# A change to a kernel

A Trainium2 kernel in raw Bass. Each change is traced through the code before it is run; then its result is given, and at the end why.

## The inputs

From the reference program:

~~~python
kernel_name = 'mk_flamingo_gated_d1_seqx_r4_ed6da2'
~~~

The reference program's inputs, by name, type and shape:

~~~text
x: float32 [8, 512, 512]
ctx_2048: float32 [8, 1601, 512]
g_xattn: float32 [1]
g_ffn: float32 [1]
L0_xattn_wq: float32 [512, 512]
L0_xattn_bq: float32 [512]
L0_xattn_wkv: float32 [1024, 512]
L0_xattn_bkv: float32 [1024]
L0_xattn_wp: float32 [512, 512]
L0_xattn_bp: float32 [512]
L0_ffn_gate_w: float32 [32, 512]
L0_ffn_gate_bias: float32 [32]
L0_ffn_w1: float32 [32, 512, 256]
L0_ffn_w2: float32 [32, 256, 512]
L0_ffn_w3: float32 [32, 512, 256]
L0_ffn_shared_gate: float32 [512, 512]
L0_ffn_shared_up: float32 [512, 512]
L0_ffn_shared_down: float32 [512, 512]
~~~

## The kernel

This version passes the check below. Parts that the changes do not touch are left out, as marked.

~~~python
from contextlib import ExitStack
import concourse.bass as bass
from concourse import mybir
FP32, FP16, BF16, I32, U32 = (mybir.dt.float32, mybir.dt.float16, mybir.dt.bfloat16,
                              mybir.dt.int32, mybir.dt.uint32)
ALU = mybir.AluOpType
ACT = mybir.ActivationFunctionType
X_AXIS = mybir.AxisListType.X
B, N, D = 8, 512, 512
M = 1601
HEADS, DH = 16, 32
P = 128
TT = N // P
DC = D // P
KT = (M + P - 1) // P
GROUPS, GH = 4, 4
# ... lines 17 to 22 stand in the diff
KSPLIT = 3 * DH
SCALE = 1.0 / float(DH) ** 0.5
EPS = 1e-5
ROUND = 12582912.0
CT_SLOTS = 3
SBANKS, NBANKS, HALVES = 2, 4, 3
POOL_STEPS = [kt for kt in range(KT) if kt not in (4, 8, KT - 1)]
FIRST_SUMS = 4
MAX_STEPS = range(3, KT - 1)
# ... lines 32 to 41 stand in the diff
DMA = 16
def rows(t):
    return min(P, M - t * P)
def group(b, g):
    return b * GROUPS + g
def step_of(b, g, kt):
    return group(b, g) * KT + kt
def adds_before(s):
    return (s // KT) * len(POOL_STEPS) + POOL_STEPS.index(s % KT)
# ... lines 51 to 57 stand in the diff
    return [("oT", b, g), ("sumT", b, g)]
def lead_tiles(b, g, kt):
# ... lines 60 to 72 stand in the diff
        if kt == KT - 1:
            tiles += [("maxT", nb, ng)]
    if g == 0 and b:
        tiles += [("v", b, t) for t in V_AT if V_AT[t] == kt]
        tiles += head_tiles(b - 1, GROUPS - 1) if kt == 2 else []
        tiles += [("oiT", b - 1, c) for c in range(DC)] if kt == O_TURN else []
        tiles += [("y", b - 1, t) for t in range(TT) if min(Y_AT + t, KT - 1) == kt]
    if g == 1 and kt == LATE_HEADS:
        tiles += head_tiles(b, 0)
    if g >= 2 and kt == 2:
        tiles += head_tiles(b, g - 1)
    if g == 2 and b + 1 < B:
        tiles += [("ctxT", b + 1, t) for t in range(KT) if CTX_AT[t] == kt]
# ... lines 86 to 90 left out
def first_tiles():
    order = []
# ... lines 93 to 100 left out
def ffn_tiles(f):
    order = gate_tiles(f)
# ... lines 103 to 110 left out
class Ring:
    def __init__(self):
        order = [("setup", name, c) for name in ("wqT", "wpT", "wkT", "wvT") for c in range(DC)]
        order += [("setup", "gateT"), ("setup", "swp")]
        order += first_tiles()
        for at in steps():
            order += lead_tiles(*at) + fill_tiles(*at)
        order += head_tiles(B - 1, GROUPS - 1) + [("hT", 0, c) for c in range(DC)] + [("logits", 0)]
        for f in range(B):
            order += ffn_tiles(f)
        order += [("hgT", 0)]
# ... lines 122 to 134 stand in the diff
        self.k = 0
    def mark(self, instruction):
        self.k += 1
        instruction.then_inc(self.sem, 1)
    def value(self):
        return self.k
    def settle(self):
        self.engine.wait_ge(self.sem, self.value())
    def carry_wait(self):
        self.engine.sem_inc(self.wait_carrier, 1)
def build(nc, x, ctx_in, g_xattn, g_ffn, wq, bq, wkv, bkv, wp, bp, gate_w, gate_bias, w1, w2, w3,
# ... lines 146 to 148 left out
    h_scr = nc.dram_tensor("h_rows", [TOK + CAP, D], FP32).ap()
    h_v = h_scr[0:TOK, :].rearrange("(b t p) d -> b p t d", p=P, t=TT)
    x1_scr = nc.dram_tensor("x1_rows", [TOK, D], FP32).ap()
    x1_v = x1_scr.rearrange("(b t p) d -> b p t d", p=P, t=TT)
    slot_scr = nc.dram_tensor("slot_rows", [CAP * E, 2], FP32).ap()
    slot_v = slot_scr.rearrange("(c e) w -> c e w", e=E)
# ... lines 155 to 161 stand in the diff
        def sb(name, shape, dt):
            return ctx.enter_context(nc.sbuf_tensor(name, shape, dt))
        def sem(name):
            return ctx.enter_context(nc.semaphore(name))
        ident = sb("ident", [P, P], FP32)
        identb = sb("identb", [P, P], BF16)
        tri = sb("tri", [P, P], BF16)
        onesb = sb("onesb", [P, P], BF16)
# ... lines 170 to 175 stand in the diff
        wkv_lo = sb("wkv_lo", [P, 2, DC, D], FP16)
        gateT = sb("gateT", [P, DC, E], FP32)
# ... lines 178 to 186 left out
        xin = sb("xin", [P, TT, D], FP32)
        work = sb("work", [P, TT, D], FP32)
        q_int = sb("q_int", [P, TT, D], BF16)
        qT_int = sb("qT_int", [P, DC, N], BF16)
        oT_int = sb("oT_int", [P, DC, N], BF16)
        stats = sb("stats", [P, TT, 6], FP32)
# ... lines 193 to 198 stand in the diff
        so = sb("so", [P, TT], FP32)
        sx_row = sb("sx_row", [P, N], FP32)
        ctx_raw = sb("ctx_raw", [P, CT_SLOTS, D], FP32)
        ctx_hi_flat = sb("ctx_hi", [P, DC * M], FP16)
        ctx_hi = ctx_hi_flat[:, :].rearrange("p (c m) -> p c m", c=DC)
        ctx_lo_flat = sb("ctx_lo", [P, DC * M], FP16)
# ... lines 205 to 208 left out
        q_hi = sb("q_hi", [P, N], FP16)
# ... lines 210 to 213 left out
        k_stack = k_flat[0:KSPLIT + 1, :].rearrange("p (r j m) -> p r j m", r=2, j=GH)
        q_stack = sb("q_stack", [KSPLIT + 1, 2, GH, N], FP16)
        piece_max = sb("piece_max", [P, GH * TT, PIECES], FP32)
        row_max = sb("row_max", [P, GH * TT], FP32)
        max_row = sb("max_row", [GH * TT, P], FP16)
# ... lines 219 to 268 left out
        e_y = [p_sb[:, 4 + u, :] for u in range(2)]
        e_act = p_sb[:, 6, :].rearrange("p (u f n) -> p u f n", u=2, f=FC)
# ... lines 271 to 277 stand in the diff
        small_in = sem("small_in")
        raw_w_in = [sem(f"raw_w_in{i}") for i in range(2)]
# ... lines 280 to 283 left out
        bank_full = [sem(f"bank_full{i}") for i in range(NBANKS)]
        bank_free = [sem(f"bank_free{i}") for i in range(NBANKS)]
        dve_step = sem("dve_step")
        pool_step = sem("pool_step")
# ... lines 288 to 293 stand in the diff
        ctx_raw_in = [sem(f"ctx_raw_in{i}") for i in range(CT_SLOTS)]
        x_var_ready = sem("x_var_ready")
# ... lines 296 to 301 stand in the diff
        k_hi_ready = sem("k_hi_ready")
        x_biased = sem("x_biased")
        q_split = sem("q_split")
# ... lines 305 to 311 stand in the diff
        probs_used = sem("probs_used")
        probs_added = sem("probs_added")
# ... lines 314 to 316 left out
        h_ready = sem("h_ready")
# ... lines 318 to 334 left out
        e_act_ready = sem("e_act_ready")
        e_y_ready = sem("e_y_ready")
# ... lines 337 to 347 stand in the diff
        def _(sp):
            w_v = {"wq": wq.rearrange("(r p) d -> p r d", p=P), "wp": wp.rearrange("(r p) d -> p r d", p=P),
# ... lines 350 to 353 left out
            for dst, src in ((bq_col, bq), (bk_col, bkv[0:D])):
                sp.dma_start(dst[:, :], src.rearrange("(r p) -> p r", p=P), allow_slow_non_contiguous=True).then_inc(small_in, DMA)
            for dst, src in ((bp_row, bp), (bv_row, bkv[D:2 * D]), (gbias, gate_bias)):
                sp.dma_start(dst[:, :], src.rearrange("(o n) -> o n", o=1).to_broadcast([P, src.shape[0]])
# ... lines 358 to 370 left out
            def context_in(b, t):
# ... lines 372 to 381 stand in the diff
                sp.wait_ge(q_split, group(b, g) + 1)
                for j in heads:
                    src = slice(j * DH, (j + 1) * DH)
                    for k, part in enumerate((q_hi, q_hi, q_lo)):
                        sp.dma_start(q_stack[k * DH:(k + 1) * DH, g % 2, j, :], part[src, :]).then_inc(stack_in[j], DMA)
            def stack_keys(b, g, heads):
                wait_read(sp, "k", b, g, PIECES - 1)
                for j in heads:
                    src = slice(j * DH, (j + 1) * DH)
# ... lines 391 to 397 stand in the diff
                else:
                    stack_queries(b, g, range(GH))
                    for j in range(GH):
# ... lines 401 to 416 stand in the diff
            maxima_turned(0, 0)
# ... lines 418 to 424 stand in the diff
                        stacks(nb, ng)
# ... lines 426 to 432 stand in the diff
                        for t in range(CT_SLOTS):
                            context_in(b + 1, t)
                    if g == 2 and b + 1 < B:
                        for t in range(CT_SLOTS, KT):
                            context_in(b + 1, t)
                    if nb < B:
                        maxima_turned(nb, ng)
# ... lines 440 to 452 stand in the diff
            for wt, src in ((sg, shared_gate), (su, shared_up), (sd, shared_down)):
                sp.dma_start(wt[:, :, :], src.rearrange("(c p) n -> p c n", p=P)).then_inc(shared_in, DMA)
# ... lines 455 to 472 left out
            sp.wait_ge(slots_written, B * TT * TOPK * DMA)
# ... lines 474 to 490 stand in the diff
                for c in range(DC):
                    ps = open_tile("setup", name, c)[:, :].bitcast(BF16)
                    for r in range(4):
                        last = nc.tensor.transpose(ps[:, r * P:(r + 1) * P], q_int[:, r, c * P:(c + 1) * P], identb[:, :])
                    close(last, "setup", name, c)
            for w, name in enumerate(("wkT", "wvT")):
                pe.wait_ge(raw_w_in[w], 2 * DMA)
                for c in range(DC):
                    ps = open_tile("setup", name, c)
# ... lines 500 to 517 left out
            def tile(key):
                kind, b = key[0], key[1]
                if kind == "ctxT":
                    t = key[2]
                    w = rows(t)
                    uses = -(-(KT - t % CT_SLOTS) // CT_SLOTS)
                    pe.wait_ge(ctx_raw_in[t % CT_SLOTS], (b * uses + t // CT_SLOTS + 1) * DMA)
                    ps = open_tile(*key)
                    for c in range(DC):
                        last = nc.tensor.transpose(ps[:, c * P:c * P + w], ctx_raw[0:w, t % CT_SLOTS, c * P:(c + 1) * P],
                                                   ident[0:w, 0:w])
                elif kind == "v":
                    t = key[2]
                    w = rows(t)
                    wait_read(pe, "ctxT", b, t)
                    ps = open_tile(*key)
                    n = 0
                    for a, wt in ((ctx_hi, wkv_hi), (ctx_lo, wkv_hi), (ctx_hi, wkv_lo)):
                        for c in range(DC):
                            last = nc.tensor.matmul(ps[0:w, :], a[:, c, t * P:t * P + w], wt[:, 1, c, :],
# ... lines 538 to 544 stand in the diff
                    ps = open_tile(*key)
# ... lines 546 to 548 left out
                elif kind == "q":
# ... lines 550 to 552 left out
                    ps = open_tile(*key)
# ... lines 554 to 556 left out
                elif kind == "k":
                    g, i = key[2:]
                    at, w = PIECE_AT[i], PIECE[i]
                    if i == 0:
                        wait_read(pe, "ctxT", b, KT - 1)
                    ps = open_tile(*key)
                    n = 0
                    for a, wt in ((ctx_hi, wkv_hi), (ctx_lo, wkv_hi), (ctx_hi, wkv_lo)):
                        for c in range(DC):
                            last = nc.tensor.matmul(ps[:, 0:w], wt[:, 0, c, g * P:(g + 1) * P], a[:, c, at:at + w],
                                                    start=(n == 0), stop=(n == 3 * DC - 1))
                            n += 1
                elif kind == "max":
# ... lines 570 to 579 stand in the diff
                    last = nc.tensor.transpose(ps[0:GH * TT, 0:P], row_max[:, :], ident[:, :])
                elif kind == "oT":
                    pe.wait_ge(heads_copied, group(b, key[2]) + 1)
                    ps = open_tile(*key)
                    for t in range(TT):
                        last = nc.tensor.transpose(ps[:, t * P:(t + 1) * P], oT_sb[:, t * P:(t + 1) * P], ident[:, :])
                elif kind == "sumT":
                    pe.wait_ge(sums_copied, group(b, key[2]) + 1)
                    ps = open_tile(*key)
                    for t in range(TT):
# ... lines 590 to 596 stand in the diff
                    t = key[2]
                    for c in range(DC):
                        wait_read(pe, "oiT", b, c)
                    ps = open_tile(*key)
# ... lines 601 to 603 left out
                elif kind == "hT":
                    c = key[2]
                    pe.wait_ge(h_back, (b + 1) * DMA)
                    ps = open_tile(*key)
# ... lines 608 to 642 left out
            def scores_of(s, g, j):
                kt = s % KT
                w = rows(kt)
                if kt == 0 and j == 0:
                    pe.wait_ge(max_in, (s // KT + 1) * DMA)
                if s * GH + j >= SBANKS:
                    pe.wait_ge(probs_ready, s * GH + j - SBANKS + 1)
                nc.tensor.matmul(s_ps[j % SBANKS][0:w, :], k_stack[:, g % 2, j, kt * P:kt * P + w],
                                 q_stack[:, g % 2, j, :], start=True, stop=True).then_inc(scores_ready, 1)
# ... lines 652 to 717 left out
            for e in range(E):
# ... lines 719 to 731 left out
                ps = open_tile("ey", e)
# ... lines 733 to 735 left out
                close(last, "ey", e)
# ... lines 737 to 742 stand in the diff
                for c in range(DC):
                    ps = full(act, "setup", name, c)[:, :].bitcast(BF16)
                    nc.scalar.copy(dst[:, c, :], ps[:, 0:D]).then_inc(free_of("setup", name, c), 1)
            for w, name in enumerate(("wkT", "wvT")):
                for c in range(DC):
                    ps = full(act, "setup", name, c)
                    nc.scalar.copy(wkv_hi[:, w, c, :], ps[:, :]).then_inc(w_hi_ready, 1)
            ps = full(act, "setup", "gateT")
            nc.scalar.copy(gateT[:, :, :].rearrange("p c e -> p (c e)"), ps[:, 0:DC * E]).then_inc(free_of("setup", "gateT"), 1)
# ... lines 752 to 757 stand in the diff
                    t = key[2]
                    w = rows(t)
                    ps = full(act, *key)
                    nc.scalar.copy(ctx_hi[:, :, t * P:t * P + w],
                                   ps[:, :].rearrange("p (c m) -> p c m", c=DC)[:, :, 0:w]).then_inc(ctx_hi_ready, 1)
                elif kind == "k":
                    g, i = key[2:]
                    at, w = PIECE_AT[i], PIECE[i]
                    if i == 0 and group(b, g):
                        for j in range(GH):
                            act.wait_ge(stack_in[j], group(b, g) * 6 * DMA)
                    ps = full(act, *key)
                    nc.scalar.activation(k_hi[:, at:at + w], ps[:, 0:w], ACT.Identity,
                                         bias=bk_col[:, g:g + 1]).then_inc(k_hi_ready, 1)
                elif kind == "maxT":
                    ps = full(act, *key)
                    nc.scalar.mul(max_row[:, :], ps[0:GH * TT, 0:P], -1.0).then_inc(max_row_ready, 1)
                    act.wait_ge(max_row_ready, group(b, key[2]) + 1)
                    act.sem_inc(free_of(*key), 1)
                elif kind == "xT":
                    ps = full(act, *key)[:, :].bitcast(BF16)
                    nc.scalar.copy(qT_int[:, key[2], :], ps[:, 0:N]).then_inc(free_of(*key), 1)
                elif kind == "sx":
                    ps = full(act, *key)
                    nc.scalar.copy(sx_row[:, :], ps[:, :]).then_inc(free_of(*key), 1)
                elif kind == "oiT":
                    ps = full(act, *key)[:, :].bitcast(BF16)
                    nc.scalar.copy(oT_int[:, key[2], :], ps[:, 0:N]).then_inc(free_of(*key), 1)
                elif kind == "hT":
                    ps = full(act, *key)
                    nc.scalar.copy(hT[:, key[2], :], ps[:, :]).then_inc(free_of(*key), 1)
                elif kind == "logits":
# ... lines 790 to 792 left out
                    nc.scalar.activation(scores[:, :, :].rearrange("p t e -> p (t e)"), ps[:, 0:TT * E],
                                         ACT.Sigmoid).then_inc(free_of(*key), 1)
# ... lines 795 to 800 left out
            def exp_of(s, j):
                kt = s % KT
                w, slot = rows(kt), s % HALVES
                before = s - HALVES
                if before >= 0 and j == 0:
                    act.wait_ge(probs_used, before + 1)
                if before >= 0 and before % KT in POOL_STEPS:
                    act.wait_ge(probs_added, adds_before(before) * GH + j + 1)
# ... lines 809 to 813 left out
            def copy_sums(n):
                act.wait_ge(acc_summed, n + 1)
# ... lines 816 to 823 stand in the diff
                if kt == 0 and s:
# ... lines 825 to 827 left out
                for j in range(GH):
                    exp_of(s, j)
                    for key in fill[len(fill) * j // GH:len(fill) * (j + 1) // GH]:
# ... lines 831 to 849 stand in the diff
                               ).then_inc(free_of("hgT", e), 1)
            copy_rows(0)
            for e in range(E):
                ps = full(act, "eg", e)
# ... lines 854 to 857 left out
        def _(dve):
# ... lines 859 to 867 left out
            def quantise_rows(src, tiles):
                for t in tiles:
                    step.mark(V.tensor_scalar(src[:, t, :], src[:, t, :], inv[:, t:t + 1], 127.0, ALU.mult, ALU.min))
                step.settle()
                for t in tiles:
                    step.mark(V.tensor_scalar(src[:, t, :], src[:, t, :], -127.0, ROUND, ALU.max, ALU.add))
                step.settle()
                for t in tiles:
                    last = V.tensor_scalar(q_int[:, t, :], src[:, t, :], ROUND, None, ALU.subtract)
                    if t < TT - 1:
                        step.mark(last)
                return last
            def quantise(src, scale_out):
# ... lines 881 to 886 stand in the diff
                dve.wait_ge(raw_w_in[w], DMA)
                if w:
                    for c in range(DC):
                        full(dve, "setup", "wqT", c)
                quantise(probs[:, w], scale).then_inc(w_int_ready, 1)
            for w, name in enumerate(("wkT", "wvT")):
                for c in range(DC):
                    ps = full(dve, "setup", name, c)
                    dve.wait_ge(w_hi_ready, w * DC + c + 1)
                    V.tensor_tensor(wkv_lo[:, w, c, :], ps[:, :], wkv_hi[:, w, c, :], ALU.subtract
                                    ).then_inc(free_of("setup", name, c), 1)
            dve.wait_ge(tanh_ready, 1)
            dve.wait_ge(rows_init, 3 * DMA)
            ps = full(dve, "setup", "swp")
            V.tensor_scalar(swp_row[:, :], ps[:, :], tanhs[:, 0:1], None, ALU.mult).then_inc(free_of("setup", "swp"), 1)
            step.mark(V.tensor_scalar(bq_col[:, :], bq_col[:, :], SCALE, None, ALU.mult))
            V.tensor_scalar(bp_row[:, :], bp_row[:, :], tanhs[:, 0:1], None, ALU.mult).then_inc(row_consts_ready, 1)
            def variances(ready):
                for t in range(TT):
                    step.mark(V.bn_stats(stats[:, t, :], xin[:, t, :]))
                step.settle()
                for t in range(TT):
                    last = V.bn_aggr(mv[:, t, :], stats[:, t, :])
# ... lines 910 to 961 stand in the diff
                    t = key[2]
                    w = rows(t)
                    dve.wait_ge(ctx_hi_ready, b * KT + t + 1)
                    ps = r_ps[ring.bank(*key)]
                    V.tensor_tensor(ctx_lo[:, :, t * P:t * P + w],
                                    ps[:, :].rearrange("p (c m) -> p c m", c=DC)[:, :, 0:w],
                                    ctx_hi[:, :, t * P:t * P + w], ALU.subtract).then_inc(free_of(*key), 1)
                elif kind == "v":
                    t = key[2]
                    w = rows(t)
                    ps = full(dve, *key)
                    V.tensor_tensor(v_sb[0:w, t, :], ps[0:w, :], bv_row[0:w, :], ALU.add).then_inc(free_of(*key), 1)
                elif kind == "q":
# ... lines 975 to 977 left out
                    if group(b, g):
                        for j in range(GH):
                            dve.wait_ge(stack_in[j], group(b, g) * 6 * DMA)
                    ps = full(dve, *key)
                    V.scalar_tensor_tensor(out=qf[:, :], in0=ps[:, :], scalar=swq[:, g:g + 1], in1=sx_row[:, :],
                                           op0=ALU.mult, op1=ALU.mult).then_inc(free_of(*key), 1)
                    wait_read(dve, *key)
                    step.mark(V.tensor_scalar(qf[:, :], qf[:, :], SCALE, bq_col[:, g:g + 1], ALU.mult, ALU.add))
                    step.settle()
                    step.mark(V.tensor_copy(q_hi[:, :], qf[:, :]))
                    step.settle()
                    V.tensor_tensor(q_lo[:, :], qf[:, :], q_hi[:, :], ALU.subtract).then_inc(q_split, 1)
                elif kind == "k":
                    g, i = key[2:]
                    at, w = PIECE_AT[i], PIECE[i]
                    dve.wait_ge(k_hi_ready, group(b, g) * PIECES + i + 1)
                    V.scalar_tensor_tensor(out=k_lo[:, at:at + w], in0=r_ps[ring.bank(*key)][:, 0:w], scalar=bk_col[:, g:g + 1],
                                           in1=k_hi[:, at:at + w], op0=ALU.add, op1=ALU.subtract
# ... lines 996 to 1004 stand in the diff
                    heads_out(b, key[2])
                elif kind == "y":
# ... lines 1007 to 1009 left out
                    ps = full(dve, *key)
                    V.scalar_tensor_tensor(out=work[:, t, :], in0=ps[:, :], scalar=so[:, t:t + 1], in1=swp_row[:, :],
                                           op0=ALU.mult, op1=ALU.mult).then_inc(free_of(*key), 1)
                    wait_read(dve, *key)
                    step.mark(V.tensor_tensor(xin[:, t, :], xin[:, t, :], work[:, t, :], ALU.add))
            def heads_out(b, g):
# ... lines 1016 to 1019 left out
                V.reciprocal(rsum[:, :, :].rearrange("p t j -> p (t j)"), pss[:, 0:TT * GH]
                             ).then_inc(free_of("sumT", b, g), 1)
                wait_read(dve, "sumT", b, g)
                for t in range(TT):
                    last = V.tensor_tensor(
                        work[:, t, g * P:(g + 1) * P].rearrange("p (j d) -> p j d", j=GH),
                        po[:, t * P:(t + 1) * P].rearrange("p (j d) -> p j d", j=GH),
                        rsum[:, t, :].unsqueeze(2).to_broadcast([P, GH, DH]), ALU.mult)
                    if t < TT - 1:
                        step.mark(last)
                last.then_inc(free_of("oT", b, g), 1)
                wait_read(dve, "oT", b, g)
# ... lines 1032 to 1038 stand in the diff
                if g == 2 and b + 1 < B:
                    x_part(b + 1, kt)
                if g == 0 and b:
                    o_part(b - 1, kt)
# ... lines 1043 to 1049 stand in the diff
                                          gbias[:, :].unsqueeze(1).to_broadcast([P, TT, E]), ALU.add))
                step.settle()
# ... lines 1052 to 1055 left out
                step.settle()
                step.mark(V.tensor_tensor(gsum[:, :, 0:EGROUPS], top8[:, :, :, 0], top8[:, :, :, 1], ALU.add))
                step.settle()
# ... lines 1059 to 1088 left out
            def expert_masks():
# ... lines 1090 to 1095 left out
                with nc.allow_low_precision("counts of 0 and 1") if hasattr(nc, "allow_low_precision") else ExitStack():
                    V.tensor_reduce(out=chosen[:, :, :], in_=onehot[:, :, :, :].rearrange("p t k e -> p t e k"),
                                    op=ALU.add, axis=X_AXIS).then_inc(chosen_ready, 1)
# ... lines 1099 to 1102 left out
                dve.sem_inc(scores_read, 1)
# ... lines 1104 to 1116 left out
            def swiglu(c):
# ... lines 1118 to 1120 left out
                V.tensor_tensor(gsil[:, :], pg[:, :], sig[:, :], ALU.mult).then_inc(free_of("gate", f, c), 1)
# ... lines 1122 to 1125 left out
                V.tensor_tensor(actT[:, c, :], pu[:, :], gsil[:, :], ALU.mult).then_inc(act_ready, 1)
                dve.wait_ge(act_ready, n)
                dve.sem_inc(free_of("up", f, c), 1)
            def add_shared(t):
                ps = full(dve, "down", f, t)
                x1 = x1_in[f % 2]
                V.scalar_tensor_tensor(out=x1[:, t, :], in0=ps[:, :], scalar=tanhs[:, 1:2], in1=x1[:, t, :],
                                       op0=ALU.mult, op1=ALU.add).then_inc(free_of("down", f, t), 1)
            for f in range(B):
                for c, part in enumerate((scores_in_groups, best_groups_and_experts, expert_masks, expert_weights)):
                    swiglu(c)
                    part()
# ... lines 1138 to 1144 stand in the diff
                                carry[:, :].unsqueeze(1).to_broadcast([P, TT, E]), ALU.add).then_inc(free_of("cum", f), 1)
                wait_read(dve, "cum", f)
                ps = full(dve, "total", f)
                V.tensor_tensor(carry[:, :], ps[:, 0:E], carry[:, :], ALU.add).then_inc(free_of("total", f), 1)
                dve.wait_ge(x1_back, (f + 1) * DMA)
                for t in range(TT):
                    step.mark(V.tensor_tensor(picked[:, t, :, :], onehot[:, t, :, :],
                                              cum[:, t, :].unsqueeze(1).to_broadcast([P, TOPK, E]), ALU.mult))
                step.settle()
# ... lines 1154 to 1168 left out
                dve.sem_inc(out_ready, 1)
            for e in range(E):
# ... lines 1171 to 1173 left out
                V.tensor_tensor(e_gsil[:, :], pg[:, 0:FC * P], e_sig[:, :], ALU.mult).then_inc(free_of("eg", e), 1)
# ... lines 1175 to 1179 left out
                dve.sem_inc(free_of("eu", e), 1)
# ... lines 1181 to 1188 left out
                dve.sem_inc(free_of("ey", e), 1)
        @block.gpsimd
        def _(pool):
# ... lines 1192 to 1207 left out
            pool.sem_inc(consts_ready, 1)
            pool.sem_inc(payload_free, 1)
# ... lines 1210 to 1240 left out
            for f in range(B):
# ... lines 1242 to 1256 left out
                pool.sem_inc(payload_free, 1)
            pool.wait_ge(h_out, B * DMA)
            pool.wait_ge(out_written, B * DMA)
# ... lines 1260 to 1266 stand in the diff
                                     bounds_check=TOK + CAP - 1, oob_is_err=True).then_inc(e_rows_in[e % UN], DMA)
            def add_rows(e):
# ... lines 1269 to 1307 left out
~~~

## The check

Each version is built for the chip and then run in the instruction-level simulator with its race detector on. The run must end, and the outputs must be finite and agree with the reference within bounds. A version can fail by a data race, a semaphore race, a deadlock, NaN or inf, wrong values, a read of memory that it has not written, or a refusal by the build. The simulator fills memory that was never written with NaN and refuses most reads of bytes that still belong to an earlier tile.

## Change 1, to the kernel above

~~~diff
--- before.py
+++ after.py
@@ -17,6 +17,9 @@
 PIECES = 4
 PIECE = [M // PIECES + (1 if i < M % PIECES else 0) for i in range(PIECES)]
 PIECE_AT = [sum(PIECE[:i]) for i in range(PIECES)]
+PAIRS = PIECES // 2
+MAX_WIDE = [max(PIECE[2 * i:2 * i + 2]) for i in range(PAIRS)]
+MAX_AT = [(PIECE_AT[2 * i], PIECE_AT[2 * i + 1] + PIECE[2 * i + 1] - MAX_WIDE[i]) for i in range(PAIRS)]
 E, TOPK, EGROUPS, EPG, CAP, F, FS = 32, 4, 4, 8, 128, 256, 512
 TOK = B * N
 FSC, FC = FS // P, F // P
@@ -32,10 +35,11 @@
 V_AHEAD = 6
 V_AT = {6: 1, 7: 2, 8: 4, 9: 5, 10: 7, 11: 8, 12: 10}
 CTX_AT = [2, 2, 3, 3, 4, 5, 6, 7, 8, 9, 10, 11, 12]
-X_STATS, X_STD, X_NORM, X_SCALE, X_QUANT = 2, 3, 4, 6, 7
-O_SCALE, O_QUANT, O_TURN, Y_AT = 3, 4, 9, 10
-H_STATS, H_STD, H_NORM, LATE_HEADS = 0, 1, 2, 10
-VAR_AT = 5
+X_STATS, X_STD, X_RSTD, X_NORM, X_SCALE, X_ROUND, X_CLIP, X_INT = 1, 2, 3, (4, 5), 6, (7, 8), (8, 9), (10, 11)
+O_SCALE, O_ROUND, O_CLIP, O_INT, O_TURN, Y_AT = 3, (4, 5), (5, 6), (7, 8), 9, 10
+H_STATS, H_STD, H_RSTD, H_NORM, LATE_HEADS = 0, 1, 2, (3, 4), 10
+HALF_TILES = (range(TT // 2), range(TT // 2, TT))
+FIRST_X = 1
 UN = 4
 AHEAD = UN - 1
 HALF = D // 2
@@ -51,7 +55,7 @@
 def key_tiles(b, g):
     return [("k", b, g, i) for i in range(PIECES)]
 def max_tiles(b, g):
-    return [("max", b, g, j, qt, i) for j in range(GH) for qt in range(TT) for i in range(PIECES)]
+    return [("max", b, g, j, qt, i) for j in range(GH) for qt in range(TT) for i in range(PAIRS)]
 def x_tiles(b):
     return [("xT", b, c) for c in range(DC)] + [("sx", b)]
 def head_tiles(b, g):
@@ -60,13 +64,13 @@
     nb, ng = (b, g + 1) if g + 1 < GROUPS else (b + 1, 0)
     if kt or nb == B:
         return []
-    return (x_tiles(nb) if ng == 0 else [("q", nb, ng)]) + key_tiles(nb, ng)[0:2]
+    return (x_tiles(nb) if ng == 0 else []) + [("q", nb, ng)] + key_tiles(nb, ng)[0:2]
 def fill_tiles(b, g, kt):
     nb, ng = (b, g + 1) if g + 1 < GROUPS else (b + 1, 0)
     tiles = []
     if nb < B:
         if kt == 1:
-            tiles += key_tiles(nb, ng)[2:4] + ([("q", nb, ng)] if ng == 0 else [])
+            tiles += key_tiles(nb, ng)[2:4]
         if kt in MAX_STEPS:
             every, at = max_tiles(nb, ng), kt - MAX_STEPS[0]
             tiles += every[len(every) * at // len(MAX_STEPS):len(every) * (at + 1) // len(MAX_STEPS)]
@@ -122,13 +126,24 @@
         for e in range(E):
             order += [("eg", e), ("eu", e)] + ([("hgT", e + 1)] if e + 1 < E else []) + [("ey", e)]
         assert len(set(order)) == len(order)
-        self.n = {key: i for i, key in enumerate(order)}
+        self.banks, self.count, self.before = {}, {}, {}
+        uses, held, at = [0] * NBANKS, [None] * NBANKS, 0
+        for key in order:
+            wide = 2 if key[0] == "max" else 1
+            at += at % wide
+            banks = [(at + i) % NBANKS for i in range(wide)]
+            at += wide
+            uses[banks[-1]] += 1
+            self.banks[key], self.count[key] = banks, uses[banks[-1]]
+            self.before[key] = sorted({held[k] for k in banks if held[k]})
+            for k in banks:
+                held[k] = (banks[-1], uses[banks[-1]])
     def bank(self, *key):
-        return self.n[key] % NBANKS
-    def uses_before(self, *key):
-        return self.n[key] // NBANKS
+        return self.banks[key][0]
+    def signal(self, *key):
+        return self.banks[key][-1]
     def done(self, *key):
-        return self.n[key] // NBANKS + 1
+        return self.count[key]
 class Steps:
     def __init__(self, engine, sem, wait_carrier=None):
         self.engine, self.sem, self.wait_carrier = engine, sem, wait_carrier
@@ -155,7 +170,6 @@
     w1_v = w1.rearrange("e (c p) f -> e p c f", p=P)
     w3_v = w3.rearrange("e (c p) f -> e p c f", p=P)
     w2_v = w2.rearrange("e (c p) d -> e p c d", p=P)
-    max_scr = nc.dram_tensor("max_rows", [2, GH * TT, P], FP16).ap()
     ring = Ring()
     ctx = ExitStack()
     with ctx:
@@ -170,6 +184,7 @@
         ones = sb("ones", [P, DH], FP32)
         lane = sb("lane", [P, E], FP32)
         eps = sb("eps", [P, 1], FP32)
+        rounder = sb("rounder", [P, 2], FP32)
         wqT = sb("wqT", [P, DC, D], BF16)
         wpT = sb("wpT", [P, DC, D], BF16)
         wkv_hi = sb("wkv_hi", [P, 2, DC, D], FP16)
@@ -193,6 +208,7 @@
         mv = sb("mv", [P, TT, 2], FP32)
         std = sb("std", [P, TT], FP32)
         rstd = sb("rstd", [P, TT], FP32)
+        shift = sb("shift", [P, TT], FP32)
         amax = sb("amax", [P, TT], FP32)
         sx = sb("sx", [P, TT], FP32)
         inv = sb("inv", [P, TT], FP32)
@@ -271,7 +287,8 @@
         e_sig, e_gsil = p_sb[:, 7, 0:FC * P], p_sb[:, 7, FC * P:2 * FC * P]
         e_slots = slot_init
         s_ps = [ctx.enter_context(nc.psum_tensor(f"s_ps{j}", [P, 512], FP32)) for j in range(SBANKS)]
-        r_ps = [ctx.enter_context(nc.psum_tensor(f"r_ps{i}", [P, 512], FP32)) for i in range(NBANKS)]
+        r_all = ctx.enter_context(nc.psum_tensor("r_all", [P, NBANKS, 512], FP32))
+        r_ps = [r_all[:, i, :] for i in range(NBANKS)]
         o_ps = ctx.enter_context(nc.psum_tensor("o_ps", [P, 512], FP32))
         sum_ps = ctx.enter_context(nc.psum_tensor("sum_ps", [P, 512], FP32))
         consts_ready = sem("consts_ready")
@@ -288,6 +305,7 @@
         dve_wait_carrier = sem("dve_wait_carrier")
         pool_wait_carrier = sem("pool_wait_carrier")
         tanh_ready = sem("tanh_ready")
+        rounder_ready = sem("rounder_ready")
         w_hi_ready = sem("w_hi_ready")
         x_in = sem("x_in")
         x_again = sem("x_again")
@@ -296,6 +314,15 @@
         x_std_ready = sem("x_std_ready")
         h_var_ready = sem("h_var_ready")
         h_std_ready = sem("h_std_ready")
+        x_rstd_ready = sem("x_rstd_ready")
+        h_rstd_ready = sem("h_rstd_ready")
+        x_normed = sem("x_normed")
+        x_inv_ready = sem("x_inv_ready")
+        o_inv_ready = sem("o_inv_ready")
+        x_rounded = sem("x_rounded")
+        o_rounded = sem("o_rounded")
+        x_clipped = sem("x_clipped")
+        o_clipped = sem("o_clipped")
         x_quantised = sem("x_quantised")
         o_quantised = sem("o_quantised")
         ctx_hi_ready = sem("ctx_hi_ready")
@@ -305,7 +332,6 @@
         stack_in = [sem(f"stack_in{j}") for j in range(GH)]
         row_max_ready = sem("row_max_ready")
         max_row_ready = sem("max_row_ready")
-        max_out = sem("max_out")
         max_in = sem("max_in")
         scores_ready = sem("scores_ready")
         probs_ready = sem("probs_ready")
@@ -337,11 +363,10 @@
         rows_added = [sem(f"rows_added{h}") for h in range(2)]
         block = ctx.enter_context(nc.Block())
         def full(eng, *key):
-            k = ring.bank(*key)
-            eng.wait_ge(bank_full[k], ring.done(*key))
-            return r_ps[k]
+            eng.wait_ge(bank_full[ring.signal(*key)], ring.done(*key))
+            return r_ps[ring.bank(*key)]
         def free_of(*key):
-            return bank_free[ring.bank(*key)]
+            return bank_free[ring.signal(*key)]
         def wait_read(eng, *key):
             eng.wait_ge(free_of(*key), ring.done(*key))
         @block.sync
@@ -372,10 +397,10 @@
                 last = (b, t - CT_SLOTS) if t >= CT_SLOTS else (b - 1, t - CT_SLOTS + KT - (KT % CT_SLOTS))
                 if t >= CT_SLOTS:
                     key = ("ctxT", b, t - CT_SLOTS)
-                    sp.wait_ge(bank_full[ring.bank(*key)], ring.done(*key))
+                    sp.wait_ge(bank_full[ring.signal(*key)], ring.done(*key))
                 elif b:
                     key = ("ctxT", b - 1, max(u for u in range(KT) if u % CT_SLOTS == t))
-                    sp.wait_ge(bank_full[ring.bank(*key)], ring.done(*key))
+                    sp.wait_ge(bank_full[ring.signal(*key)], ring.done(*key))
                 sp.dma_start(ctx_raw[0:rows(t), t % CT_SLOTS, :], ctx_in[b, t * P:t * P + rows(t), :]
                              ).then_inc(ctx_raw_in[t % CT_SLOTS], DMA)
             def stack_queries(b, g, heads):
@@ -391,7 +416,7 @@
                     for k, part in enumerate((k_hi, k_lo, k_hi)):
                         sp.dma_start(k_stack[k * DH:(k + 1) * DH, g % 2, j, :], part[src, :]).then_inc(stack_in[j], DMA)
             def stacks(b, g):
-                if g == 0:
+                if (b, g) == (0, 0):
                     stack_keys(b, g, range(GH))
                     for j in range(GH):
                         stack_queries(b, g, [j])
@@ -401,16 +426,14 @@
                         stack_keys(b, g, [j])
             def maxima_turned(b, g):
                 sp.wait_ge(max_row_ready, group(b, g) + 1)
-                sp.dma_start(max_scr[g % 2], max_row[:, :]).then_inc(max_out, DMA)
-                sp.wait_ge(max_out, (group(b, g) + 1) * DMA)
                 sp.dma_start(q_stack[KSPLIT:KSPLIT + 1, g % 2, :, :].rearrange("o j n -> o (j n)"),
-                             max_scr[g % 2].rearrange("(o a) n -> o (a n)", o=1)).then_inc(max_in, DMA)
+                             max_row[:, :]).then_inc(max_in, DMA)
             def rows_out(b):
-                sp.wait_ge(h_ready, b + 1)
+                sp.wait_ge(h_ready, (b + 1) * TT)
                 sp.dma_start(h_v[b], work[:, :, :]).then_inc(h_out, DMA)
                 sp.dma_start(x1_v[b], xin[:, :, :]).then_inc(x1_out, DMA)
             for t in range(KT):
-                if t == CT_SLOTS:
+                if t == 1:
                     sp.dma_start(xin[:, :, :], x_v[0]).then_inc(x_in, DMA)
                 context_in(0, t)
             stacks(0, 0)
@@ -418,7 +441,7 @@
             for b in range(B):
                 for g in range(GROUPS):
                     if g == 0 and b:
-                        sp.wait_ge(x_quantised, b + 1)
+                        sp.wait_ge(x_quantised, (b + 1) * TT)
                         sp.dma_start(xin[:, :, :], x_v[b - 1]).then_inc(x_again, DMA)
                     nb, ng = (b, g + 1) if g + 1 < GROUPS else (b + 1, 0)
                     if nb < B:
@@ -426,7 +449,7 @@
                     if g == 1 and b:
                         rows_out(b - 1)
                     if g == 1 and b + 1 < B:
-                        sp.wait_ge(x_quantised, b + 1)
+                        sp.wait_ge(x_quantised, (b + 1) * TT)
                         if b:
                             sp.wait_ge(x1_out, b * DMA)
                         sp.dma_start(xin[:, :, :], x_v[b + 1]).then_inc(x_in, DMA)
@@ -440,13 +463,13 @@
             def ffn_in(f):
                 if f >= 2:
                     key = ("hT", f - 2, DC - 1)
-                    sp.wait_ge(bank_full[ring.bank(*key)], ring.done(*key))
+                    sp.wait_ge(bank_full[ring.signal(*key)], ring.done(*key))
                     sp.wait_ge(out_written, (f - 1) * DMA)
                 sp.wait_ge(h_out, (f + 1) * DMA)
                 sp.wait_ge(x1_out, (f + 1) * DMA)
                 sp.dma_start(h_in[f % 2], h_v[f]).then_inc(h_back, DMA)
                 sp.dma_start(x1_in[f % 2], x1_v[f]).then_inc(x1_back, DMA)
-            sp.wait_ge(x_quantised, B)
+            sp.wait_ge(x_quantised, B * TT)
             sp.dma_start(xin[:, :, :], x_v[B - 1]).then_inc(x_again, DMA)
             sp.wait_ge(acc_summed, B * GROUPS)
             ffn_in(0)
@@ -474,17 +497,16 @@
             sp.dma_start(e_slots[:, :, :], slot_v).then_inc(e_slots_in, DMA)
             for e in range(UN, E):
                 key = ("ey", e - UN)
-                sp.wait_ge(bank_full[ring.bank(*key)], ring.done(*key))
+                sp.wait_ge(bank_full[ring.signal(*key)], ring.done(*key))
                 expert_weights_in(e)
         @block.tensor
         def _(pe):
             def open_tile(*key):
-                k = ring.bank(*key)
-                if ring.uses_before(*key):
-                    pe.wait_ge(bank_free[k], ring.uses_before(*key))
-                return r_ps[k]
+                for k, count in ring.before[key]:
+                    pe.wait_ge(bank_free[k], count)
+                return r_ps[ring.bank(*key)]
             def close(last, *key):
-                last.then_inc(bank_full[ring.bank(*key)], 1)
+                last.then_inc(bank_full[ring.signal(*key)], 1)
             pe.wait_ge(consts_ready, 1)
             for w, name in enumerate(("wqT", "wpT")):
                 pe.wait_ge(w_int_ready, w + 1)
@@ -538,7 +560,7 @@
                                                     start=(n == 0), stop=(n == 3 * DC - 1))
                             n += 1
                 elif kind == "xT":
-                    pe.wait_ge(x_quantised, b + 1)
+                    pe.wait_ge(x_quantised, (b + 1) * TT)
                     int_transposes(*key)
                     return
                 elif kind == "sx":
@@ -570,10 +592,11 @@
                     g, j, qt, i = key[2:]
                     if (qt, i) == (0, 0):
                         pe.wait_ge(stack_in[j], (group(b, g) + 1) * 6 * DMA)
-                    at, w = PIECE_AT[i], PIECE[i]
-                    ps = open_tile(*key)
-                    last = nc.tensor.matmul(ps[:, 0:w], q_stack[0:KSPLIT, g % 2, j, qt * P:(qt + 1) * P],
-                                            k_stack[0:KSPLIT, g % 2, j, at:at + w], start=True, stop=True)
+                    w = MAX_WIDE[i]
+                    open_tile(*key)
+                    for ps, at in zip(r_ps[ring.bank(*key):], MAX_AT[i]):
+                        last = nc.tensor.matmul(ps[:, 0:w], q_stack[0:KSPLIT, g % 2, j, qt * P:(qt + 1) * P],
+                                                k_stack[0:KSPLIT, g % 2, j, at:at + w], start=True, stop=True)
                 elif kind == "maxT":
                     pe.wait_ge(row_max_ready, group(b, key[2]) + 1)
                     ps = open_tile(*key)
@@ -590,7 +613,7 @@
                         last = nc.tensor.matmul(ps[:, t * GH:(t + 1) * GH], sum_sb[:, t * P:(t + 1) * P],
                                                 ident[:, ::DH], start=True, stop=True)
                 elif kind == "oiT":
-                    pe.wait_ge(o_quantised, b + 1)
+                    pe.wait_ge(o_quantised, (b + 1) * TT)
                     int_transposes(*key)
                     return
                 elif kind == "y":
@@ -737,6 +760,7 @@
         @block.scalar
         def _(act):
             act.wait_ge(small_in, 8 * DMA)
+            act.wait_ge(rounder_ready, 1)
             nc.scalar.activation(tanhs[:, :], tanhs[:, :], ACT.Tanh).then_inc(tanh_ready, 1)
             for w, name in enumerate(("wqT", "wpT")):
                 dst = (wqT, wpT)[w]
@@ -752,6 +776,42 @@
             def deviations(ready, count, done):
                 act.wait_ge(ready, count)
                 nc.scalar.activation(std[:, :], mv[:, :, 1], ACT.Sqrt, bias=eps[:, :]).then_inc(done, 1)
+            def normalised(dst, tiles, ready, count, done):
+                act.wait_ge(ready, count)
+                for t in tiles:
+                    nc.scalar.activation(dst[:, t, :], xin[:, t, :], ACT.Identity, scale=rstd[:, t:t + 1],
+                                         bias=shift[:, t:t + 1]).then_inc(done, 1)
+            def rounded(src, tiles, ready, count, done):
+                act.wait_ge(ready, count)
+                for t in tiles:
+                    nc.scalar.activation(src[:, t, :], src[:, t, :], ACT.Identity, scale=inv[:, t:t + 1],
+                                         bias=rounder[:, 0:1]).then_inc(done, 1)
+            def integers(src, tiles, ready, count, done):
+                for t in tiles:
+                    act.wait_ge(ready, count + t + 1)
+                    nc.scalar.activation(q_int[:, t, :], src[:, t, :], ACT.Identity, bias=rounder[:, 1:2]).then_inc(done, 1)
+            def x_part(b, at):
+                if at == X_STD:
+                    deviations(x_var_ready, b + 1, x_std_ready)
+                for half, tiles in enumerate(HALF_TILES):
+                    if at == X_NORM[half]:
+                        normalised(xin, tiles, x_rstd_ready, b + 1, x_normed)
+                    if at == X_ROUND[half]:
+                        rounded(xin, tiles, x_inv_ready, b + 1, x_rounded)
+                    if at == X_INT[half]:
+                        integers(xin, tiles, x_clipped, b * TT, x_quantised)
+            def o_part(b, at):
+                for half, tiles in enumerate(HALF_TILES):
+                    if at == O_ROUND[half]:
+                        rounded(work, tiles, o_inv_ready, b + 1, o_rounded)
+                    if at == O_INT[half]:
+                        integers(work, tiles, o_clipped, b * TT, o_quantised)
+            def h_part(b, at):
+                if at == H_STD:
+                    deviations(h_var_ready, b + 1, h_std_ready)
+                for half, tiles in enumerate(HALF_TILES):
+                    if at == H_NORM[half]:
+                        normalised(work, tiles, h_rstd_ready, b + 1, h_ready)
             def tile(key):
                 kind, b = key[0], key[1]
                 if kind == "ctxT":
@@ -816,8 +876,8 @@
                 nc.scalar.copy(sum_sb[:, :], sum_ps[:, :]).then_inc(sums_copied, 1)
             for key in first_tiles():
                 tile(key)
-                if key == ("ctxT", 0, VAR_AT):
-                    deviations(x_var_ready, 1, x_std_ready)
+                if key[0] == "ctxT":
+                    x_part(0, key[2] - FIRST_X)
             for b, g, kt in steps():
                 s = step_of(b, g, kt)
                 fill = fill_tiles(b, g, kt)
@@ -831,19 +891,24 @@
                         tile(key)
                 if kt == 0 and s:
                     copy_sums(s // KT - 1)
-                if g == 2 and kt == X_STD and b + 1 < B:
-                    deviations(x_var_ready, b + 2, x_std_ready)
-                if g == 1 and kt == H_STD and b:
-                    deviations(h_var_ready, b, h_std_ready)
+                if g == 2 and b + 1 < B:
+                    x_part(b + 1, kt)
+                if g == 0 and b:
+                    o_part(b - 1, kt)
+                if g == 1 and b:
+                    h_part(b - 1, kt)
             copy_heads(B * GROUPS - 1)
             copy_sums(B * GROUPS - 1)
             for key in [("hT", 0, c) for c in range(DC)] + [("logits", 0)]:
                 tile(key)
+            for at in O_ROUND + O_INT:
+                o_part(B - 1, at)
             for f in range(B):
                 for key in ffn_tiles(f):
                     tile(key)
                     if key == ("y", B - 1, TT - 1):
-                        deviations(h_var_ready, B, h_std_ready)
+                        for at in (H_STD,) + H_NORM:
+                            h_part(B - 1, at)
             def copy_rows(e):
                 ps = full(act, "hgT", e)
                 nc.scalar.copy(e_rowsT[:, e % 2, :, :].rearrange("p c n -> p (c n)"), ps[:, :]
@@ -881,6 +946,8 @@
                 row_scales(src, scale_out)
                 return quantise_rows(src, range(TT))
             step.mark(V.memset(carry[:, :], 0.0))
+            step.mark(V.memset(rounder[:, 0:1], ROUND))
+            V.memset(rounder[:, 1:2], -ROUND).then_inc(rounder_ready, 1)
             step.mark(V.memset(gsum[:, :, :], -3.0e38))
             step.mark(V.memset(k_stack[KSPLIT:KSPLIT + 1, :, :, :], 1.0))
             for w, scale in enumerate((swq, swp)):
@@ -910,52 +977,40 @@
                     if t < TT - 1:
                         step.mark(last)
                 last.then_inc(ready, 1)
-            def inverse_std(done, n):
+            def inverse_std(done, n, ready):
                 dve.wait_ge(done, n)
                 step.mark(V.reciprocal(rstd[:, :], std[:, :]))
                 step.settle()
-            def normalised(dst, t):
-                return V.tensor_scalar(dst[:, t, :], xin[:, t, :], mv[:, t, 0:1], rstd[:, t:t + 1],
-                                       ALU.subtract, ALU.mult)
+                V.scalar_tensor_tensor(out=shift[:, :], in0=mv[:, :, 0], scalar=-1.0, in1=rstd[:, :],
+                                       op0=ALU.mult, op1=ALU.mult).then_inc(ready, 1)
+            def clip_rows(src, tiles, ready, count, done):
+                for t in tiles:
+                    dve.wait_ge(ready, count + t + 1)
+                    V.tensor_scalar(src[:, t, :], src[:, t, :], ROUND + 127.0, ROUND - 127.0, ALU.min, ALU.max).then_inc(done, 1)
             def x_part(b, at):
                 if at == X_STATS:
                     dve.wait_ge(x_in, (b + 1) * DMA)
                     variances(x_var_ready)
-                elif at == X_NORM:
-                    inverse_std(x_std_ready, b + 1)
-                    for t in range(TT // 2):
-                        step.mark(normalised(xin, t))
-                elif at == X_NORM + 1:
-                    for t in range(TT // 2, TT):
-                        step.mark(normalised(xin, t))
-                    step.settle()
+                elif at == X_RSTD:
+                    inverse_std(x_std_ready, b + 1, x_rstd_ready)
                 elif at == X_SCALE:
+                    dve.wait_ge(x_normed, (b + 1) * TT)
                     row_scales(xin, sx)
-                elif X_QUANT <= at < X_QUANT + TT:
-                    last = quantise_rows(xin, [at - X_QUANT])
-                    if at - X_QUANT == TT - 1:
-                        last.then_inc(x_quantised, 1)
+                    dve.sem_inc(x_inv_ready, 1)
+                elif at in X_CLIP:
+                    clip_rows(xin, HALF_TILES[X_CLIP.index(at)], x_rounded, b * TT, x_clipped)
             def o_part(b, at):
                 if at == O_SCALE:
                     row_scales(work, so)
-                elif O_QUANT <= at < O_QUANT + TT:
-                    last = quantise_rows(work, [at - O_QUANT])
-                    if at - O_QUANT == TT - 1:
-                        last.then_inc(o_quantised, 1)
+                    dve.sem_inc(o_inv_ready, 1)
+                elif at in O_CLIP:
+                    clip_rows(work, HALF_TILES[O_CLIP.index(at)], o_rounded, b * TT, o_clipped)
             def h_part(b, at):
                 if at == H_STATS:
                     step.settle()
                     variances(h_var_ready)
-                elif at == H_NORM:
-                    inverse_std(h_std_ready, b + 1)
-                    for t in range(TT // 2):
-                        step.mark(normalised(work, t))
-                elif at == H_NORM + 1:
-                    for t in range(TT // 2, TT):
-                        last = normalised(work, t)
-                        if t < TT - 1:
-                            step.mark(last)
-                    last.then_inc(h_ready, 1)
+                elif at == H_RSTD:
+                    inverse_std(h_std_ready, b + 1, h_rstd_ready)
             def tile(key):
                 kind, b = key[0], key[1]
                 if kind == "ctxT":
@@ -996,9 +1051,11 @@
                                            ).then_inc(free_of(*key), 1)
                 elif kind == "max":
                     g, j, qt, i = key[2:]
-                    ps = full(dve, *key)
-                    V.reduce_max(piece_max[:, j * TT + qt, i:i + 1], ps[:, 0:PIECE[i]], X_AXIS).then_inc(free_of(*key), 1)
-                    if (j, qt, i) == (GH - 1, TT - 1, PIECES - 1):
+                    full(dve, *key)
+                    k = ring.bank(*key)
+                    V.reduce_max(piece_max[:, j * TT + qt, 2 * i:2 * i + 2], r_all[:, k:k + 2, 0:MAX_WIDE[i]], X_AXIS
+                                 ).then_inc(free_of(*key), 1)
+                    if (j, qt, i) == (GH - 1, TT - 1, PAIRS - 1):
                         wait_read(dve, *key)
                         V.reduce_max(row_max[:, :], piece_max[:, :, :], X_AXIS).then_inc(row_max_ready, 1)
                 elif kind == "sumT":
@@ -1032,7 +1089,7 @@
             for key in first_tiles():
                 tile(key)
                 if key[0] == "ctxT":
-                    x_part(0, X_STATS if key[2] == VAR_AT - 1 else key[2] - VAR_AT - 1 + X_NORM if key[2] > VAR_AT else -1)
+                    x_part(0, key[2] - FIRST_X)
             for b, g, kt in steps():
                 for key in lead_tiles(b, g, kt) + fill_tiles(b, g, kt):
                     tile(key)
@@ -1043,7 +1100,8 @@
                 if g == 1 and b:
                     h_part(b - 1, kt)
             heads_out(B - 1, GROUPS - 1)
-            quantise(work, so).then_inc(o_quantised, 1)
+            for at in (O_SCALE,) + O_CLIP:
+                o_part(B - 1, at)
             def scores_in_groups():
                 wait_read(dve, "logits", f)
                 step.mark(V.tensor_tensor(biased[:, :, :], scores[:, :, :],
@@ -1138,7 +1196,7 @@
                 if f == 0:
                     for t in range(TT):
                         tile(("y", B - 1, t))
-                    for at in (H_STATS, H_NORM, H_NORM + 1):
+                    for at in (H_STATS, H_RSTD):
                         h_part(B - 1, at)
                 ps = full(dve, "cum", f)
                 V.tensor_tensor(cum[:, :, :], ps[:, 0:TT * E].rearrange("p (t e) -> p t e", t=TT),
@@ -1260,7 +1318,7 @@
             pool.wait_ge(e_slots_in, DMA)
             def gather(e):
                 key = ("ey", e - UN) if e >= UN else ("down", B - 1, TT - 1)
-                pool.wait_ge(bank_full[ring.bank(*key)], ring.done(*key))
+                pool.wait_ge(bank_full[ring.signal(*key)], ring.done(*key))
                 step.carry_wait()
                 G.indirect_dma_start(out=e_rows[e % UN][:, :], out_offset=None, in_=h_scr,
                                      in_offset=bass.IndirectOffsetOnAxis(ap=e_slots[:, e, 0:1].bitcast(I32), axis=0),
~~~

### Trace

1. The diff, in order.
- Constants: PAIRS, MAX_WIDE and MAX_AT; new X/O/H schedules.
- Tile lists: `("q", nb, 0)` moves from fill kt 1 to lead kt 0; max tiles go from 64 to 32 a group.
- Ring: banks, signal, count and before replace n.
- `max_scr` and `max_out` go; `rounder`, `shift` and ten semaphores come; the r_ps banks become slices of `r_all`.
- SP: stack order for (b>0, 0), a direct max_row DMA, counts times TT, an earlier x load.
- PE: open_tile waits on `before`; two matmuls for each max tile.
- ACT: normalise, round and integer stages.
- DVE: rounder memsets, shift, clip_rows, paired reduce_max, new tails.
- Pool: signal in gather.

2. Max pieces. M = 1601 gives PIECE = [401, 400, 400, 400] and PIECE_AT = [0, 401, 801, 1201]. MAX_WIDE = [401, 400]; MAX_AT = ((0, 400), (801, 1201)). The pair covers 0..400 and 400..800, then 801..1200 and 1201..1600. Column 400 is seen twice, which is harmless to a maximum. Each matmul writes at most 401 fp32, within one bank. The reduce reads [P, 2, w] and writes piece_max columns 2i:2i+2; with i = 0, 1 all four columns are written. No unwritten PSUM column is read.

3. Ring. `at += at % wide` starts a wide tile at bank 0 or 2, so the slice k:k+2 stays in range and `zip(r_ps[bank:], ...)` gives exactly two banks. The signal is bank 1 or 3. Trial: narrow in 0 (sem 0, count 1), narrow in 1 (sem 1, count 1), wide over 2,3 (sem 3), wide over 0,1: before = {(0,1),(1,1)}, own count (1,2). The next narrow in 0 waits (1,2) and has count 2 on sem 0. Can an increment of bank_free[0] come early? Its opening waits for the wide tile, whose opening waited for sem 0 at 1, so increments are chained. Bank 1 is only ever held with signal 1. A skipped bank keeps its `held` entry, so its next user still waits for the true last tile. PE closes on the second matmul, and the Trainium skill's TensorE page states that matmuls complete in program order. This closes both bank races and ambiguous counts.

4. max_row DMA. Source [16, 128] is ordered (j·TT+qt, n) and the target is 4·512 = 2048 values of partition 96 in order (j, n): same element order. The shapes differ while counts agree; the printed lines do not settle whether the builder objects. No partition step is hidden in a later dim, since the source steps in dim 0. Overwrite of max_row: PE's `wait_ge(max_in, (s // KT + 1) * DMA)` at kt 0 of a group precedes its maxT tile for the next group at kt 12, and ACT waits for that tile. So the read of max_row has landed before the next write. The target row of parity (n+1)%2 was last read by group n-1's scores, before PE's maxT for n+1. Closed by the queue and max_row_ready. Removing max_out loses only the wait for the removed DRAM hop.

5. q in lead. At (b, 3, 0) the lead is xT×4, sx, q, k, k. q needs qT_int and sx_row, made earlier in the same list. q_hi is reused after `stack_in[j] >= group*6*DMA`, which belongs to the group already stacked. SP now sends queries, then keys, matching q_split before the kt 1 keys. For (0,0) the old order stays. No cycle appears.

6. Steady x pipeline, at g = 2: DVE stats 1, ACT std 2, DVE rstd and shift 3, ACT norm 4,5, DVE scale 6, ACT round 7,8, DVE clip 8,9, ACT int 10,11. Each wait points to an earlier step, or at clip step 8 to ACT's end of step 7 and at 9 to its step 8. Counts for b = 0: x_rounded 1..4, x_clipped 1..4, x_quantised 4; for b = 7: 32 = B*TT, as SP waits. First batch: at = t-1, so t = 2..12 gives 1..11 and all stages run; t = 0 gives -1, matching nothing. x is loaded after context 0, ahead of DVE's wait.

7. Is inv complete when `dve.sem_inc(x_inv_ready, 1)` fires? The end of row_scales is left out. The retained `quantise` calls row_scales and then immediately reads inv, with no settle between, so the passing code needs the settling inside row_scales. That supports the increment.

8. Shared small buffers. rstd and shift: DVE rewrites for x only after x_std_ready, and for h only after h_std_ready, each of which ACT gives behind its earlier normalisations. The ScalarE queue is strict FIFO on the skill's TensorE page. inv: DVE waits for all four x_rounded or o_rounded before the next row_scales. mv: shift reads it after x_std_ready, hence after bn_aggr completed. std: ACT rewrites after a later variance signal, issued after the settled reciprocal.

9. q_int now has ACT as writer. Its earlier PE readers (setup wpT, xT, oiT) were each awaited by ACT through `full` before its next integer pass. xin: in its batch loop SP reloads after x_quantised, the last ACT read, or x1_out after h_ready (b+1)*TT. work: the o integer pass reads at kt 7,8; the y overwrite follows o_quantised, oiT and y. h normalisation writes after h_var_ready, which follows the settle of the y additions. heads_out's wait for h_out lies in omitted lines, but h_out still follows every h write.

10. Arithmetic: x·rstd − mean·rstd, then x·inv + 12582912 in fp32 rounds to an integer; clipping to ROUND±127 after rounding gives the same range, with bounds below 2^24. `-ROUND` restores integers exact in BF16. rounder is set by two memsets before ACT starts, signalled by the second.

11. Tail. DVE does O_SCALE (3), clips 5 and 6; ACT does 4, 5, 7, 8 after hT 0 and logits, which PE can finish without o_quantised. Then H_STATS and H_RSTD on DVE pair with H_STD and norms 3,4 on ACT at key y. Values: h_ready ends at 32. No cycle.

12. Legality: r_all is 8 KiB a partition, four banks; with two, one and one it totals eight. SBUF grows by 24 bytes of data. Bias and scale are [P,1] operands, which ScalarE takes.

13. Forecast: a pass is likeliest. The riskiest access is the two-bank max tile, closed by `self.before` and the signal bank; remaining doubt is the unequal-shape DMA and the omitted end of row_scales.

Verdict before the run: it passes the check (chance of passing: 77 in 100).

### Result

The version passed the check.

## Why change 1 passed

A near version deadlocked:

~~~text
DeadlockException: Deadlock detected!
simulate(): machine quiescent with 11 timeline(s) still parked — deadlock:
  Core 0: ACT waits for PE, PE waits for ACT.
  Core 0: ACT is stuck at I-18498 (TensorCopy, kernel.py:839): bank_full1 (Sem109) is 10 and must be >= 11. PE I-1834 (Matmult, kernel.py:538) would add 1, but comes 4 instructions after I-1830, where PE is stuck; 686 more instructions would add to it.
  Core 0: PE is stuck at I-1830 (EventSemaphore, just before kernel.py:538): x_quantised (Sem141) is 2 and must be >= 4. ACT I-19038 (Activation, kernel.py:792) would add 1, but comes 319 instructions after I-18498, where ACT is stuck; 27 more instructions would add to it.
[cut]
~~~

From that version to this one:

~~~diff
--- before.py
+++ after.py
@@ -40,5 +40,5 @@
 H_STATS, H_STD, H_RSTD, H_NORM, LATE_HEADS = 0, 1, 2, (3, 4), 10
 HALF_TILES = (range(TT // 2), range(TT // 2, TT))
-FIRST_X = 2
+FIRST_X = 1
 UN = 4
 AHEAD = UN - 1
@@ -434,5 +434,5 @@
                 sp.dma_start(x1_v[b], xin[:, :, :]).then_inc(x1_out, DMA)
             for t in range(KT):
-                if t == CT_SLOTS:
+                if t == 1:
                     sp.dma_start(xin[:, :, :], x_v[0]).then_inc(x_in, DMA)
                 context_in(0, t)
~~~

The first batch has no steady loop to drive its x stages. Both ACT and DVE run them from `x_part(0, key[2] - FIRST_X)` after each context tile. KT is 13, so t ends at 12. The last stage is the second entry of `X_INT`, (10, 11), and needs 12 - FIRST_X to reach 11.

`FIRST_X = 1` gives exactly 11, so ACT issues both halves of `integers` and x_quantised reaches 4. PE waits for that value at `pe.wait_ge(x_quantised, (b + 1) * TT)`.

With `FIRST_X = 2` the last value is 10. Only tiles 0 and 1 are converted, and the message shows x_quantised at 2, needing 4. The next increment is in ACT's later code, behind a bank_full1 wait that stuck PE must satisfy. The count fits: seven later batches give 28 increments, the named one plus "27 more". The rule comes from the code, and the message confirms it.

The earlier stats step, now after t = 2, still finds its data because the x load waits for no context tile. Moving that load from t = 3 to t = 1 likely affects only timing; that single variation was not run.

The trace in hindsight. Step 6 decided it: "t = 2..12 gives 1..11 and all stages run" is the count that the near version misses by one. Step 13 ranked the two-bank max tile as riskiest, while the near fault lay in the schedule offset. Step 7 inferred the settling inside row_scales from left-out lines, and step 11 took the order of hT, logits and the final oiT tiles partly from omitted lists. The pass settles, for the build and simulator, the unequal-shape max_row DMA and the row_scales doubt; the chip was not run.

To carry over. When a stage schedule is driven by a loop with an offset, check that the last trip minus the offset still reaches the last stage, and that its increments sum to the consumer's wait.
